# A change to a kernel

A Trainium2 kernel in raw Bass. Each change is traced through the code before it is run; then its result is given, and at the end why.

## The inputs

From the reference program:

~~~python
kernel_name = 'mk_vit_tower_postln_d1_tok_img1024_r4_4dbc27'
~~~

The reference program's inputs, by name, type and shape:

~~~text
x: float32 [8, 3, 256, 256]
L0_tok_scharr: float32 [2, 1, 3, 3]
L0_attn_Wq: float32 [256, 256]
L0_attn_bq: float32 [256]
L0_attn_Wk: float32 [256, 256]
L0_attn_bk: float32 [256]
L0_attn_Wv: float32 [256, 256]
L0_attn_bv: float32 [256]
L0_ffn_Wr: float32 [256, 8]
L0_ffn_W1: float32 [8, 256, 1024]
L0_ffn_W2: float32 [8, 1024, 256]
~~~

## The kernel

This version passes the check below. Parts that the changes do not touch are left out, as marked.

~~~python
from contextlib import ExitStack
import numpy as np
import concourse.bass as bass
from concourse import mybir
P = 128
ALU = mybir.AluOpType
ACT = mybir.ActivationFunctionType
AX_X = mybir.AxisListType.X
F32 = mybir.dt.float32
F32R = mybir.dt.float32r
BF16 = mybir.dt.bfloat16
U32 = mybir.dt.uint32
# ... lines 13 to 31 left out
):
    B, CH, S, D = x.shape
    E, _, F = W1.shape
    DC, SC, FC = D // P, S // P, F // P
    T = B * S
# ... lines 37 to 44 left out
    SCALE = float(D) ** -0.5
# ... lines 46 to 48 left out
    with ExitStack() as ctx:
        def sb(name, shape, dt=F32):
            return ctx.enter_context(nc.sbuf_tensor(name, shape, dt))
        def sem(name):
            return ctx.enter_context(nc.semaphore(name))
        bank = [ctx.enter_context(nc.psum_tensor(f"bank{i}", [P, 512], F32)) for i in range(8)]
        BIAS_OUT = 64
        ident = sb("ident", [P, P])
# ... lines 57 to 77 left out
        bias_dot = sb("bias_dot", [P, 1])
        VG, XG, VCOLS = D, D + E, D + 2 * E + 2
        side = sb("side", [P, DC, VCOLS - D])
# ... lines 81 to 97 left out
        wvT_hi, wvT_lo = halves(3 * DC * S + DC * D, DC, VCOLS)
        GRAY_AT = 3 * DC * S + DC * (D + VCOLS)
# ... lines 100 to 117 left out
        val = sb("val", [P, 2, SC, VCOLS - 2])
        gate_in = sb("gate_in", [P, 2, SC, E])
        gate = sb("gate", [P, SC, E])
        score = tokens_mem[:, 10 * D:12 * D].rearrange("p (c s) -> p c s", c=SC)
        nmax = sb("nmax", [P, SC])
        rowc = sb("rowc", [P, SC])
        nbias = sb("nbias", [P, SC])
        prob = sb("prob", [P, SC, S])
        psumr = sb("psumr", [P, 2, SC])
# ... lines 127 to 130 left out
        mv = sb("mv", [P, SC, 2])
        ve = sb("ve", [P, SC])
        nmean = sb("nmean", [P, SC])
# ... lines 134 to 146 left out
        onehots = sb("onehots", [P, B + 1, E], BF16)
# ... lines 148 to 170 left out
        def pick(b, s):
            return sums[:, s, :] if b == B - 1 else tokens_mem[:, s * CAP:(s + 1) * CAP]
# ... lines 173 to 190 left out
        late_probs_ready = sem("late_probs_ready")
        late_turned = sem("late_turned")
        late_probT_ready = sem("late_probT_ready")
        late_attn_done = sem("late_attn_done")
        pick_ready = sem("pick_ready")
        early_turned = sem("early_turned")
        blue_ready = sem("blue_ready")
        warm_ready = sem("warm_ready")
        wr_centred = sem("wr_centred")
# ... lines 200 to 205 stand in the diff
        bias_in = sem("bias_in")
        consts_in = sem("consts_in")
        attn_w_in = sem("attn_w_in")
        wv_in = sem("wv_in")
        still_ready = sem("still_ready")
        w_in = [sem(f"w_in{i}") for i in range(2)]
        pix_in = [sem(f"pix_in{i}") for i in range(2)]
        first_pix = sem("first_pix")
# ... lines 214 to 239 left out
        v_done = sem("v_done")
# ... lines 241 to 246 left out
        rowc_ready = sem("rowc_ready")
        scores_done = sem("scores_done")
        nmax_ready = sem("nmax_ready")
        nbias_ready = sem("nbias_ready")
# ... lines 251 to 253 left out
        attn_done = sem("attn_done")
# ... lines 255 to 262 left out
        onehot_ready = sem("onehot_ready")
# ... lines 264 to 267 left out
        w_lo_ready = sem("w_lo_ready")
# ... lines 269 to 283 left out
        L = B - 1
        @block.sync
        def _(sp):
# ... lines 287 to 291 left out
            def load_first(e):
                if e >= 2:
                    sp.wait_ge(w_lo_ready, 4 * (e - 1))
# ... lines 295 to 333 left out
            for i in range(B + 2):
# ... lines 335 to 337 left out
                if i + 4 < B:
# ... lines 339 to 347 left out
            for i in range(TR):
                sp.wait_ge(rows_out[i], 16 * SC * len(range(i, B, TR)))
# ... lines 350 to 364 left out
            for i in range(2):
                sp.wait_ge(lone_out[i], 16 * (B // 2))
                sp.wait_ge(z_out[i], 16 * NS * (E // 2))
        @block.gpsimd
        def _(pool):
            steps = [0]
            def step(ins):
                steps[0] += 1
                ins.then_inc(pool_step, 1)
# ... lines 374 to 388 left out
            link(pool.memset(ident[:, :], 0.0))
            pool.affine_select(out=ident[:, :], in_=ident[:, :], compare_op=ALU.not_equal, fill=1.0,
# ... lines 391 to 404 left out
                           allow_small_or_imprecise_dtypes=True))
            step(pool.iota(slot_index, pattern=[[1, CAP]], base=1, channel_multiplier=0,
                           allow_small_or_imprecise_dtypes=True))
            step(pool.iota(token_id[:, :], pattern=[[P, T // P]], base=0, channel_multiplier=1))
            settle()
            pool.memset(minus_half[:, 0:4], -0.5).then_inc(pool_const, 1)
            def scale_rows(b):
                pool.wait_ge(var_ready, b + 1)
# ... lines 413 to 418 stand in the diff
                if b >= TR:
                    pool.wait_ge(rows_out[b % TR], 16 * SC * (b // TR))
                step(pool.tensor_copy(trow[:, b % TR, :, D + 1:D + 2].bitcast(U32),
                                      token_id[:, SC * b:SC * b + SC].unsqueeze(2)))
            def scale_lone(b):
                link(pool.tensor_tensor(v2[:, :], rstd[:, b % 2], rstd[:, b % 2], ALU.mult))
                link(pool.tensor_tensor(v2n[:, :], v2[:, :], mv[:, :, 1], ALU.mult))
                link(pool.tensor_scalar(v2e[:, :], v2n[:, :], 1.0, EPS / 4, ALU.mult, ALU.add))
                if b >= 2:
                    pool.wait_ge(lone_ready, b - 1)
# ... lines 429 to 435 stand in the diff
                                   const_gate[:, :].unsqueeze(1).broadcast_to([P, SC, E]), ALU.add
                                   ).then_inc(gate_in_ready, 1)
            def tally(b):
                pool.wait_ge(onehot_ready, b + 1)
                if b >= 1:
                    pool.wait_ge(tallied, b)
                link(pool.tensor_tensor(onehots[:, b + 1, :], onehots[:, b, :], onehot[:, b % 2, 0, :], ALU.add))
                pool.tensor_tensor(onehots[:, b + 1, :], onehots[:, b + 1, :], onehot[:, b % 2, 1, :], ALU.add
# ... lines 444 to 458 left out
            def add_blue(b):
                pool.wait_ge(blue_ready, b - 1)
                pool.wait_ge(warm_ready, b - 1)
                pool.tensor_tensor(red[:, b % 2], red[:, b % 2], pix[:, b % 2, 2], ALU.add).then_inc(gray_ready, 1)
            def clear_spare_rows():
                pool.wait_ge(gray_ready, B)
# ... lines 465 to 468 left out
            for i in range(B):
# ... lines 470 to 477 left out
                if i + 2 < B:
# ... lines 479 to 488 left out
            def scale_out(e):
# ... lines 490 to 493 left out
                pool.tensor_tensor(ynmr[:, e % 2], ynmean[:, :], yrstd[:, e % 2], ALU.mult).then_inc(yrstd_ready, 1)
# ... lines 495 to 500 left out
            def scatter_out(e):
                if e == 0:
                    for i in range(2):
                        pool.wait_ge(lone_out[i], 16 * (B // 2))
# ... lines 505 to 533 left out
        def _(act):
            def scale_blue(b):
                act.wait_ge(pix_in[b % 2], 16 * (b // 2 + 1))
                act.activation(pix[:, b % 2, 2], pix[:, b % 2, 2], ACT.Copy, scale=GRAY[2] / GRAY[0]
                               ).then_inc(blue_ready, 1)
            def gray_high(b):
# ... lines 540 to 542 left out
                act.activation(gray_hi[:, b % 2, :, 1:D + 1], red[:, b % 2], ACT.Copy).then_inc(gray_hi_ready, 1)
            def band_high(dx):
                act.wait_ge(band_ready, 2 * (dx + 1))
                act.activation(band_hi[:, dx], band[:, dx], ACT.Copy).then_inc(band_hi_ready, 1)
# ... lines 547 to 552 left out
            def tokens_high(b):
                if b >= 2:
                    act.wait_ge(scores_done, b - 1)
                for c in range(DC):
                    act.wait_ge(xT_ready, DC * b + c + 1)
                    act.activation(xT_hi[:, b % 2, c, :], xT[:, b % 2, c, :], ACT.Copy).then_inc(xT_hi_ready, 1)
            def project_keys(b):
                act.wait_ge(y_done, b + 1)
                if b >= 1:
                    act.wait_ge(scores_done, b)
                for c in range(DC):
                    ins = act.activation(yT_hi[:, c, :], bank[3][:, c * S:(c + 1) * S], ACT.Identity,
                                         bias=key_bias[:, c:c + 1])
                ins.then_inc(yT_hi_ready, 1)
            def project_values(b):
                act.wait_ge(v_done, b + 1)
                if b >= 2:
                    act.wait_ge(attn_done, b - 1)
# ... lines 571 to 576 stand in the diff
                for s in range(SC):
                    ins = act.activation(rowc[:, s:s + 1], bank[s][:, VCOLS - 2:VCOLS - 1], ACT.Identity,
                                         bias=bias_dot[:, 0:1], scale=SCALE)
                ins.then_inc(rowc_ready, 1)
            def probs(b):
                if b >= 1:
                    act.wait_ge(pT_done, b)
                for s in range(SC):
                    n = (s + 1) * P
                    act.wait_ge(nbias_ready, SC * b + s + 1)
# ... lines 587 to 603 stand in the diff
                act.wait_ge(pT_done, b + 1)
                if b >= 1:
                    act.wait_ge(attn_done, b)
                act.activation(probT[:, :], bank[7][:, 0:S + P], ACT.Copy).then_inc(probT_ready, 1)
            def norm_rows(b):
                act.wait_ge(rstd_ready, b + 1)
                if b >= TR:
                    act.wait_ge(rows_out[b % TR], 16 * SC * (b // TR))
                for s in range(SC):
                    act.activation(trow[:, b % TR, s, 0:D], resid[:, b % 2, s, :], ACT.Identity,
                                   bias=nmr[:, b % 2, s:s + 1], scale=rstd[:, b % 2, s:s + 1]).then_inc(t_ready, 1)
            def norm_lone(b):
# ... lines 616 to 619 left out
                for s in range(SC):
                    ins = act.activation(lone[:, b % 2, s, :], trow[:, b % TR, s, 0:D], ACT.Copy,
                                         scale=lone_scale[:, b % 2, s:s + 1])
                ins.then_inc(lone_ready, 1)
            def route_exp(b):
# ... lines 625 to 628 left out
                for s in range(SC):
                    ins = act.activation(lexp[:, s, :], lsub[:, s, :], ACT.Exp, scale=rstd[:, b % 2, s:s + 1],
                                         accum_out=lsum[:, s:s + 1])
                ins.then_inc(lexp_ready, 1)
            def split_high(n):
                e, k = divmod(n, 4)
                c = slice(k * PIECE, (k + 1) * PIECE)
                act.wait_ge(w_in[e % 2], 32 * (e // 2 + 1))
                if e >= 2:
                    act.wait_ge(h_used, FC * (e - 1))
                act.activation(w_hi[:, e % 2, c], w_raw[:, e % 2, c], ACT.Copy).then_inc(w_hi_ready, 1)
# ... lines 640 to 642 left out
            act.activation(still_row[:, :], one_row[:, :], ACT.Copy).then_inc(still_row_ready, 1)
            act.wait_ge(scaled_ready, 1)
            act.wait_ge(mask_ready, 1)
            for dx in range(1, TAPS):
                for f in range(2):
                    tap = f * TAPS * TAPS + dx
                    ins = act.activation(band[:, dx, f, :], tap_mask[:, 0], ACT.Copy, scale=half_taps[:, tap:tap + 1])
# ... lines 650 to 654 left out
            act.activation(gray_hi[:, 0, 0, 1:D + 1], red[:, 0, 0], ACT.Copy).then_inc(first_gray_ready, 1)
            act.wait_ge(gray_ready, 1)
            act.activation(gray_hi[:, 0, 1, 1:D + 1], red[:, 0, 1], ACT.Copy).then_inc(gray_hi_ready, 1)
            act.wait_ge(setup_mm, 3)
            for c in range(DC):
                ins = act.activation(wvT_hi[:, c, 0:D], bank[2][:, c * D:(c + 1) * D], ACT.Copy)
            ins.then_inc(wv_hi_ready, 1)
            for c in range(DC):
                edges(0, c)
            tokens_high(0)
            act.wait_ge(setup_ev, 1)
            for i in range(B):
                if 1 <= i < L:
                    gray_high(i + 1)
# ... lines 669 to 682 stand in the diff
                edges(i + 1, 0)
                if i == L - 1:
                    split_high(1)
                if i >= 1:
                    route_exp(i - 1)
                prob_t(i)
                edges(i + 1, 1)
# ... lines 690 to 697 stand in the diff
            route_exp(L)
            split_high(2)
            def ein_t(e):
                if e >= 2:
                    act.wait_ge(h_done, FC * (e - 1))
                for c, b in enumerate((3, 7) if e else (0, 1)):
                    act.wait_ge(einT_done, DC * e + c + 1)
                    act.activation(einT_hi[:, e % 2, c, :], bank[b][:, 0:CAP], ACT.Copy).then_inc(einT_hi_ready, 1)
            def hidden(e, j):
# ... lines 707 to 711 left out
            def store_sums(e):
                if e >= 1:
                    act.wait_ge(turned, e)
                for c in range(DC):
# ... lines 716 to 718 left out
                        act.wait_ge(h_used, FC * (e + 1))
                    act.activation(sums[:, c, :], bank[SUM_BANKS[c]][:, 0:CAP], ACT.Copy).then_inc(sum_ready, 1)
            def norm_out(e):
                act.wait_ge(yrstd_ready, e + 1)
                if e >= 2:
                    act.wait_ge(z_out[e % 2], 16 * NS * (e // 2))
                for j, (_, n) in enumerate(SLOTS):
                    ins = act.activation(z[0:n, e % 2, j, :], y[0:n, e % 2, j, :], ACT.Identity,
# ... lines 727 to 736 stand in the diff
                    if e == 1 and j == 6:
                        norm_lone(L)
                    if e >= 1 and j == 1:
                        store_sums(e - 1)
                    if e >= 2 and j == 2:
                        norm_out(e - 2)
                    if e + 1 < E:
                        if j in (3, 4, 7):
                            split_high(4 * (e + 1) + (3, 4, 7).index(j))
                        if j == 5:
                            ein_t(e + 1)
        @block.vector
        def _(dve):
            steps = [0]
            def step(ins):
                steps[0] += 1
                ins.then_inc(dve_step, 1)
# ... lines 754 to 758 left out
            def make_gray(b):
                dve.wait_ge(pix_in[b % 2], 16 * (b // 2 + 1))
                link(dve.scalar_tensor_tensor(red[:, b % 2], pix[:, b % 2, 1], GRAY[1] / GRAY[0], pix[:, b % 2, 0],
                                              ALU.mult, ALU.add))
                dve.scalar_tensor_tensor(red[:, b % 2], pix[:, b % 2, 2], GRAY[2] / GRAY[0], red[:, b % 2],
                                         ALU.mult, ALU.add).then_inc(gray_ready, 1)
            def red_and_green(b):
                dve.wait_ge(pix_in[b % 2], 16 * (b // 2 + 1))
                dve.scalar_tensor_tensor(red[:, b % 2], pix[:, b % 2, 1], GRAY[1] / GRAY[0], pix[:, b % 2, 0],
                                         ALU.mult, ALU.add).then_inc(warm_ready, 1)
# ... lines 769 to 772 left out
            def make_band(dx):
                if dx == 0:
                    for f in range(2):
                        tap = f * TAPS * TAPS
                        step(dve.tensor_scalar(band[:, 0, f, :], tap_mask[:, 0], half_taps[:, tap:tap + 1], None,
                                               ALU.mult))
# ... lines 779 to 781 left out
                for dy in range(1, TAPS):
                    for f in range(2):
                        tap = (f * TAPS + dy) * TAPS + dx
                        ins = dve.scalar_tensor_tensor(band[:, dx, f, :], tap_mask[:, dy], half_taps[:, tap:tap + 1],
                                                       band[:, dx, f, :], ALU.mult, ALU.add)
# ... lines 787 to 795 left out
            dve.tensor_scalar(half_taps[:, :], bank[4][:, 0:TAP_COLS], 0.5 * GRAY[0], None, ALU.mult).then_inc(scaled_ready, 1)
# ... lines 797 to 802 left out
            link(dve.scalar_tensor_tensor(red[:, 0, 0], pix[:, 0, 1, 0], GRAY[1] / GRAY[0], pix[:, 0, 0, 0],
                                          ALU.mult, ALU.add))
            dve.scalar_tensor_tensor(red[:, 0, 0], pix[:, 0, 2, 0], GRAY[2] / GRAY[0], red[:, 0, 0],
                                     ALU.mult, ALU.add).then_inc(gray_top_ready, 1)
            dve.wait_ge(pix_in[0], 16)
            link(dve.scalar_tensor_tensor(red[:, 0, 1], pix[:, 0, 1, 1], GRAY[1] / GRAY[0], pix[:, 0, 0, 1],
                                          ALU.mult, ALU.add))
            dve.scalar_tensor_tensor(red[:, 0, 1], pix[:, 0, 2, 1], GRAY[2] / GRAY[0], red[:, 0, 1],
                                     ALU.mult, ALU.add).then_inc(gray_ready, 1)
# ... lines 812 to 816 left out
            def tokens(b, c):
# ... lines 818 to 820 left out
                dve.tensor_tensor(xT[:, b % 2, c, :], edges_abs[:, c, 0, :], edges_abs[:, c, 1, :], ALU.add
# ... lines 822 to 826 left out
            def split_low(n):
                e, k = divmod(n, 4)
                c = slice(k * PIECE, (k + 1) * PIECE)
                dve.wait_ge(w_hi_ready, n + 1)
                dve.tensor_tensor(w_lo[:, e % 2, c], w_raw[:, e % 2, c], w_hi[:, e % 2, c].bitcast(F32),
                                  ALU.subtract).then_inc(w_lo_ready, 1)
            def residual_in(b, s):
# ... lines 834 to 837 left out
                ins = dve.tensor_tensor(xb[:, b % 2, s, :], bank[2][:, s * D:(s + 1) * D], bvb[:, :], ALU.add)
                step(ins) if s < SC - 1 else ins.then_inc(xb_ready, 1)
            def keys_low(b):
                dve.wait_ge(yT_hi_ready, b + 1)
                for c in range(DC):
                    ins = dve.scalar_tensor_tensor(yT_lo[:, c, :], bank[3][:, c * S:(c + 1) * S],
                                                   key_bias[:, c:c + 1], yT_hi[:, c, :].bitcast(F32),
                                                   ALU.add, ALU.subtract)
                    if c < DC - 1:
                        step(ins)
                ins.then_inc(yT_ready, 1)
            def softmax_max(b):
                dve.wait_ge(scores_done, b + 1)
# ... lines 851 to 863 stand in the diff
                for s in range(SC):
                    n = (s + 1) * P
                    dve.tensor_tensor_reduce(score[:, s, 0:n], bank[6][:, s * S:s * S + n],
                                             causal[:, S - n:S], -SCALE, -MASKED, ALU.add, ALU.min,
                                             nmax[:, s:s + 1]).then_inc(nmax_ready, 1)
                dve.wait_ge(rowc_ready, b + 1)
                for s in range(SC):
                    dve.wait_ge(nmax_ready, SC * b + s + 1)
                    dve.tensor_scalar(nbias[:, s:s + 1], nmax[:, s:s + 1], rowc[:, s:s + 1], rowc[:, s:s + 1],
                                      ALU.subtract, ALU.add).then_inc(nbias_ready, 1)
            def softmax_sum(b):
                if b == L:
                    dve.wait_ge(late_probs_ready, SC)
                else:
                    dve.wait_ge(probs_ready, b + 1)
                step(dve.reciprocal(rinv[:, b % 2, :], psumr[:, b % 2, :]))
            def residual(b):
                dve.wait_ge(attn_done, b + 1)
                settle()
                dve.wait_ge(xb_ready, b + 1)
                if b >= 2:
                    dve.wait_ge(t_ready, SC * (b - 1))
                for s, at in enumerate((7, 5)):
                    dve.scalar_tensor_tensor(resid[:, b % 2, s, :], bank[at][:, 0:D],
                                             rinv[:, b % 2, s:s + 1], xb[:, b % 2, s, :], ALU.mult, ALU.add
                                             ).then_inc(resid_ready, 1)
            def late_residual():
# ... lines 891 to 893 left out
                for n, (s, at) in enumerate(((1, 5), (0, 7))):
                    dve.wait_ge(attn_done if n else late_attn_done, L + 1 if n else 1)
                    dve.scalar_tensor_tensor(resid[:, L % 2, s, :], bank[at][:, 0:D],
                                             rinv[:, L % 2, s:s + 1], xb[:, L % 2, s, :], ALU.mult, ALU.add
# ... lines 898 to 900 left out
            def moments(b):
                if b < L:
                    for s in range(SC):
                        dve.wait_ge(resid_ready, SC * b + s + 1)
                        step(dve.bn_stats(stats[:, s, :], resid[:, b % 2, s, :]))
                if b >= 1:
                    dve.wait_ge(lone_scale_ready, b)
                settle()
# ... lines 909 to 915 stand in the diff
                dve.wait_ge(gate_in_ready, b + 1)
                settle()
                for s, at in enumerate((7, 5)):
                    step(dve.scalar_tensor_tensor(gate[:, s, :], bank[at][:, VG:VG + E], rinv[:, b % 2, s:s + 1],
                                                  gate_in[:, b % 2, s, :], ALU.mult, ALU.add))
                settle()
                link(dve.tensor_reduce(lmax[:, :], gate[:, :, :], AX_X, ALU.max))
                for s in range(SC):
                    step(dve.scalar_tensor_tensor(hrank[:, s, :], gate[:, s, :], lmax[:, s:s + 1], rank[:, s, :],
                                                  ALU.is_equal, ALU.mult))
# ... lines 926 to 939 left out
            def compare(b):
# ... lines 941 to 943 left out
                step(dve.tensor_tensor(mine[:, b % 2], onehot[:, b % 2], count, ALU.mult))
                if b < L - 1:
                    step(dve.tensor_scalar(base[:, :], best[:, b % 2], -float(CAP), float(E * CAP - 1),
                                           ALU.mult, ALU.add))
# ... lines 948 to 952 left out
            def add_places(b):
                if b >= L - 1:
                    step(dve.tensor_scalar(base[:, :], best[:, b % 2], -float(CAP), float(E * CAP - 1),
                                           ALU.mult, ALU.add))
                step(dve.tensor_reduce(place[:, :], mine[:, b % 2], AX_X, ALU.add))
            def number(b):
                settle()
                step(dve.tensor_scalar(over[:, :], place[:, :], float(CAP), float(NOWHERE), ALU.is_gt, ALU.mult))
                step(dve.tensor_tensor(basep[:, :], base[:, :], place[:, :], ALU.add))
# ... lines 962 to 964 left out
                dve.tensor_tensor(slot[:, b % TR, :], basep[:, :], over[:, :], ALU.add).then_inc(slot_ready, 1)
            dve.wait_ge(setup_mm, 2)
            key_banks = bank[3], bank[6]
            for c in range(DC):
                step(dve.tensor_copy(side[:, c, 2 * E:VCOLS - D], key_banks[c][:, D:D + 1].broadcast_to([P, 2])))
            step(dve.tensor_copy(key_bias[:, :], bank[4][:, 0:DC]))
            step(dve.tensor_scalar(bias_dot[:, :], bank[4][:, 2 * DC:2 * DC + 1], SCALE, None, ALU.mult))
# ... lines 972 to 994 left out
            link(dve.tensor_copy(wvT_hi[:, :, D:VCOLS], side[:, :, :]))
            dve.tensor_tensor(wvT_lo[:, :, D:VCOLS], side[:, :, :], wvT_hi[:, :, D:VCOLS].bitcast(F32),
# ... lines 997 to 999 left out
            for i in range(L):
# ... lines 1001 to 1007 left out
                if i >= 1:
                    residual(i - 1)
# ... lines 1010 to 1015 left out
                    compare(i - 1)
                    add_places(i - 1)
                    number(i - 1)
                softmax_sum(i)
                if i + 2 < B:
                    red_and_green(i + 2)
                else:
                    split_low(0)
                tokens(i + 1, 0)
# ... lines 1025 to 1036 stand in the diff
            moments(L - 1)
            compare(L - 1)
            softmax_sum(L)
            add_places(L - 1)
            late_residual()
            moments(L)
            route(L)
            factor(L - 1)
            number(L - 1)
            compare(L)
# ... lines 1047 to 1052 stand in the diff
                    ins = dve.tensor_tensor(einT_lo[:, e % 2, c, :], bank[b][:, 0:CAP],
                                            einT_hi[:, e % 2, c, :].bitcast(F32), ALU.subtract)
                    ins.then_inc(einT_ready, 1)
            def hidden(e, j):
                n = FC * e + j
                dve.wait_ge(h_hi_ready, n + 1)
                hi, lo = hidden_halves(n)
                dve.scalar_tensor_tensor(lo, hidden_bank(n)[:, 0:CAP], 0.0, hi.bitcast(F32), ALU.max, ALU.subtract
                                         ).then_inc(h_ready, 1)
            def expert_out(e):
                if e >= 2:
                    dve.wait_ge(z_ready, e - 1)
                dve.wait_ge(turned, e + 1)
                if e == 0:
                    dve.wait_ge(ein_in[0], 64)
                for j, (_, n) in enumerate(SLOTS):
                    at, o = TURNED[j]
                    dve.scalar_tensor_tensor(y[0:n, e % 2, j, :], bank[at][0:n, o:o + D],
                                             ein[0:n, e, j, D:D + 1], ein[0:n, e, j, 0:D],
                                             ALU.mult, ALU.add).then_inc(y_ready, 1)
            def expert_stats(e):
                for j, (_, n) in enumerate(SLOTS):
                    dve.wait_ge(y_ready, NS * e + j + 1)
                    step(dve.bn_stats(ystats[0:n, j, :], y[0:n, e % 2, j, :]))
            def expert_var(e):
# ... lines 1078 to 1080 left out
                for j, (_, n) in enumerate(SLOTS):
                    step(dve.bn_aggr(ymv[0:n, j, :], ystats[0:n, j, :]))
                settle()
                if e < E - 2:
                    step(dve.tensor_scalar(ynmean[:, :], ymv[:, :, 0], -1.0, None, ALU.mult))
                    settle()
                dve.tensor_scalar(yve[:, :], ymv[:, :, 1], EPS, None, ALU.add).then_inc(yvar_ready, 1)
            def norm_late(e, j):
                n = SLOTS[j][1]
# ... lines 1090 to 1100 stand in the diff
                        if j == (7 if e < E - 1 else 3):
                            expert_stats(e - 1)
                        if j == (7 if e < E - 1 else 4):
                            expert_var(e - 1)
                        if e == E - 1 and j == 5:
                            dve.wait_ge(yrstd_ready, e)
                            dve.wait_ge(z_out[(e - 1) % 2], 16 * NS * ((e - 1) // 2))
                            for i in range(NS):
                                norm_late(e - 1, i)
                    if e + 1 < E:
                        if j in (4, 6):
                            split_low(4 * (e + 1) + (j - 4) // 2)
                        if j == 5:
                            ein_t(e + 1)
            e = E - 1
            dve.wait_ge(z_out[e % 2], 16 * NS * (e // 2))
            for j, (_, n) in enumerate(SLOTS):
                dve.wait_ge(last_done, j + 1)
                dve.scalar_tensor_tensor(y[0:n, e % 2, j, :], bank[LAST_BANKS[j]][0:n, 0:D],
                                         ein[0:n, e, j, D:D + 1], ein[0:n, e, j, 0:D],
                                         ALU.mult, ALU.add).then_inc(y_ready, 1)
# ... lines 1122 to 1124 left out
                dve.tensor_scalar(yve[:, j:j + 1], ymv[:, j, 1:2], EPS, None, ALU.add).then_inc(yvar_ready, 1)
# ... lines 1126 to 1128 left out
        def _(pe):
# ... lines 1130 to 1134 left out
            def setup_keys():
                pe.wait_ge(attn_w_in, 16 * 2)
                pe.wait_ge(key_bias_in, 16)
                for c, to in enumerate((bank[3], bank[6])):
# ... lines 1139 to 1153 left out
            def setup_values():
                pe.wait_ge(pool_const, 1)
                pe.wait_ge(wv_in, 16)
                for c in range(DC):
                    for k in range(DC):
                        ins = pe.transpose(bank[2][:, c * D + k * P:c * D + (k + 1) * P],
                                           wv[:, k, c * P:(c + 1) * P], ident[:, :])
# ... lines 1161 to 1178 left out
            def convolve(b, c, terms=range(3), rows=range(SC)):
                if 0 in terms and b >= 1:
                    pe.wait_ge(gray_hi_ready, b + 1)
                    pe.wait_ge(rowc_ready, b)
                acc = bank[c][:, :].rearrange("p (f s) -> p f s", f=2)
                halves = (gray_hi, band_hi), (gray_lo, band_hi), (gray_hi, band_lo)
                for t in terms:
# ... lines 1186 to 1190 left out
                    for s in rows:
# ... lines 1192 to 1200 left out
                if 2 in terms and SC - 1 in rows:
                    ins.then_inc(conv_done, 1)
            def project_keys(b):
                if b >= 1:
                    pe.wait_ge(yT_ready, b)
                for t, (half, of_x) in enumerate(((wqk_hi, xT_hi), (wqk_lo, xT_hi), (wqk_hi, xT_lo))):
# ... lines 1207 to 1213 left out
                                            of_x[:, b % 2, k, :], start=(t == c == k == 0),
                                            stop=(t == 2 and k == DC - 1), skip_group_check=True)
                ins.then_inc(y_done, 1)
            def tokens_as_rows(b):
                if b >= 1:
                    pe.wait_ge(xb_ready, b)
                for c in range(DC):
                    pe.wait_ge(xT_ready, DC * b + c + 1)
                    for s in range(SC):
# ... lines 1223 to 1233 stand in the diff
                                      (wvT_hi[:, k, :], wvT_lo[:, k, :]), k == 0, k == DC - 1)
                ins.then_inc(v_done, 1)
            def scores(b):
                if b >= 1:
                    pe.wait_ge(nmax_ready, SC * b)
                pe.wait_ge(yT_hi_ready, b + 1)
                for t, (half, of_x) in enumerate(((yT_hi, xT_hi), (yT_hi, xT_lo), (yT_lo, xT_hi))):
                    if t == 2:
# ... lines 1242 to 1249 left out
            def prob_t(b):
# ... lines 1251 to 1254 left out
                pe.transpose(bank[7][:, 0:P], prob[:, 0, 0:P], ident[:, :])
                pe.transpose(bank[7][:, P:2 * P], prob[:, 1, 0:P], ident[:, :])
                pe.transpose(bank[7][:, 2 * P:3 * P], prob[:, 1, P:2 * P], ident[:, :]).then_inc(pT_done, 1)
            def attend(b):
                pe.wait_ge(probT_ready, b + 1)
                pe.matmul(bank[7][:, 0:XG], probT[:, 0:P], val[:, b % 2, 0, 0:XG], start=True, stop=True)
                pe.matmul(bank[5][:, 0:XG], probT[:, P:2 * P], val[:, b % 2, 0, 0:XG], start=True, stop=False)
                pe.matmul(bank[5][:, 0:XG], probT[:, 2 * P:3 * P], val[:, b % 2, 1, 0:XG], start=False, stop=True
                          ).then_inc(attn_done, 1)
# ... lines 1264 to 1291 left out
                    convolve(0, c, (0,), (s,))
                if s == 0:
                    setup_values()
            for t in (1, 2):
                for c in range(DC):
                    convolve(0, c, (t,))
            setup_gate()
            pe.wait_ge(setup_ev, 1)
# ... lines 1300 to 1307 stand in the diff
                    convolve(i + 1, 0)
                    convolve(i + 1, 1, (0, 1))
                    prob_t(i)
                    convolve(i + 1, 1, (2,))
                    attend(i)
                    tokens_as_rows(i + 1)
            keep_warm(4)
            def late_prob_t():
                pe.wait_ge(late_probs_ready, 1)
                pe.wait_ge(resid_ready, SC * L)
# ... lines 1318 to 1330 stand in the diff
            late_prob_t()
            late_attend()
            def place(b):
                for c in range(DC):
                    for s in range(SC):
                        pe.wait_ge(pick_ready, SC * (b - L + 1) + s + 1)
                        pe.wait_ge(t_ready, SC * b + s + 1)
                        ins = pe.matmul(bank[c][:, 0:CAP], trow[:, b % TR, s, c * P:(c + 1) * P], pick(b, s),
                                        start=False, stop=(b == L and s == SC - 1),
                                        skip_group_check=True)
# ... lines 1341 to 1347 stand in the diff
                    for j, (o, _) in enumerate(SLOTS):
                        ins = pe.matmul(bank[c][:, o:o + P], ein[:, 0, j, c * P:(c + 1) * P], ident[:, :],
                                        start=(j == 0), stop=False, is_transpose=True, skip_group_check=True)
                ins.then_inc(early_turned, 1)
            early_turn()
            place(L - 1)
            count(L)
            place(L)
            def ein_t(e):
                pe.wait_ge(ein_in[e], 16 if e < E - 1 else 32)
                pe.wait_ge(einT_ready, DC * e)
                for c, b in enumerate((3, 7)):
                    for j, (o, _) in enumerate(SLOTS):
                        ins = pe.transpose(bank[b][:, o:o + P], ein[:, e, j, c * P:(c + 1) * P], ident[:, :])
# ... lines 1362 to 1373 stand in the diff
                                  (einT_hi[:, e % 2, k, :], einT_lo[:, e % 2, k, :]), k == 0, k == DC - 1)
                if DC - 1 in parts:
                    ins.then_inc(h_done, 1)
            def wait_hidden(e, j):
                pe.wait_ge(h_ready, FC * e + j + 1)
                if j % 4 == 0:
                    pe.wait_ge(w_lo_ready, 4 * e + 3 + j // 4)
            def halves_of_hidden(n, cols):
# ... lines 1382 to 1384 left out
            def expert_out(e, j):
                n = FC * e + j
                wait_hidden(e, j)
                w = DC * F + j * D
                for c in range(DC):
                    if j == 0 and e >= 1:
                        pe.wait_ge(sum_ready, DC * (e - 1) + c + 1)
                    ins = product(bank[SUM_BANKS[c]][:, 0:CAP], halves_of_second(e, w + c * P, w + (c + 1) * P),
                                  halves_of_hidden(n, slice(0, CAP)), j == 0, j == FC - 1)
                    if j == FC - 1 and c < DC - 1:
                        ins.then_inc(chunk_done, 1)
                ins.then_inc(h_used, 1)
            def turn_out(e):
# ... lines 1398 to 1400 left out
                for i, (o, m) in enumerate(SLOTS):
                    to, at = TURNED[i]
                    for c in range(DC):
                        ins = pe.transpose(bank[to][0:m, at + c * P:at + (c + 1) * P], sums[:, c, o:o + m],
                                           ident[:, :])
# ... lines 1406 to 1409 left out
                ins = product(bank[LAST_BANKS[i]][0:m, 0:D], halves_of_hidden(FC * (E - 1) + j, slice(o, o + m)),
                              halves_of_second(E - 1, w, w + D), j == 0, j == FC - 1)
                if j == FC - 1:
                    ins.then_inc(last_done, 1)
            for k in range(DC):
                for j in range(3):
                    hidden(0, j, (k,))
            for e in range(E):
# ... lines 1418 to 1431 stand in the diff
            last_tile(0, FC - 2)
            for j in range(3):
                last_tile(1, j)
            wait_hidden(E - 1, FC - 1)
            last_tile(0, FC - 1)
            for j in range(3, FC):
                last_tile(1, j)
            pe.wait_ge(sum_ready, DC * (E - 1))
            for j in range(FC):
# ... lines 1441 to 1444 left out
def kernel(**inputs):
# ... lines 1446 to 1455 left out
    for i, (shape, dtype) in enumerate(_OUTS):
# ... lines 1457 to 1462 left out
~~~

## The check

Each version is built for the chip and then run in the instruction-level simulator with its race detector on. The run must end, and the outputs must be finite and agree with the reference within bounds. A version can fail by a data race, a semaphore race, a deadlock, NaN or inf, wrong values, a read of memory that it has not written, or a refusal by the build. The simulator fills memory that was never written with NaN and refuses most reads of bytes that still belong to an earlier tile.

## Change 1, to the kernel above

~~~diff
--- before.py
+++ after.py
@@ -200,6 +200,7 @@
         gate_in_ready = sem("gate_in_ready")
         tallied = sem("tallied")
         row_ready = sem("row_ready")
+        late_values_ready = sem("late_values_ready")
         taps_spread = sem("taps_spread")
         scaled_ready = sem("scaled_ready")
         part_ready = sem("part_ready")
@@ -413,6 +414,8 @@
                 if b >= 2:
                     pool.wait_ge(t_ready, SC * (b - 1))
                     pool.wait_ge(lexp_ready, b - 1)
+                if b == L:
+                    step(pool.tensor_scalar(nmean[:, :], mv[:, :, 0], -1.0, 0.0, ALU.mult, ALU.add))
                 link(pool.tensor_tensor(rstd[:, b % 2], ve[:, :], minus_half[:, 0:SC], ALU.pow))
                 pool.tensor_tensor(nmr[:, b % 2], nmean[:, :], rstd[:, b % 2], ALU.mult).then_inc(rstd_ready, 1)
             def number_rows(b):
@@ -429,7 +432,10 @@
                 pool.tensor_tensor(lone_scale[:, b % 2], v2e[:, :], minus_half[:, 0:SC], ALU.pow
                                    ).then_inc(lone_scale_ready, 1)
             def gate_tokens(b):
-                pool.wait_ge(rowc_ready, b + 1)
+                if b == L:
+                    pool.wait_ge(late_values_ready, SC)
+                else:
+                    pool.wait_ge(rowc_ready, b + 1)
                 if b >= 2:
                     pool.wait_ge(onehot_ready, b - 1)
                 pool.tensor_tensor(gate_in[:, b % 2], val[:, b % 2, :, XG:XG + E],
@@ -571,6 +577,13 @@
                     act.wait_ge(gate_in_ready, b - 1)
                 for s in range(SC):
                     act.activation(val[:, b % 2, s, :], bank[s][:, 0:VCOLS - 2], ACT.Copy)
+            def late_values(s):
+                act.activation(val[:, L % 2, s, :], bank[s][:, 0:VCOLS - 2], ACT.Copy).then_inc(late_values_ready, 1)
+            def late_constant(s):
+                act.wait_ge(v_done, L + SC - s)
+                act.wait_ge(nbias_ready, SC * L)
+                act.activation(rowc[:, s:s + 1], bank[s][:, VCOLS - 2:VCOLS - 1], ACT.Identity,
+                               bias=bias_dot[:, 0:1], scale=SCALE).then_inc(rowc_ready, 1)
             def row_constant(b):
                 if b >= 1:
                     act.wait_ge(nbias_ready, SC * b)
@@ -587,17 +600,17 @@
                     ins = act.activation(prob[:, s, 0:n], score[:, s, 0:n], ACT.Exp, bias=nbias[:, s:s + 1],
                                          scale=-1.0, accum_out=psumr[:, b % 2, s:s + 1])
                 ins.then_inc(probs_ready, 1)
-            def late_probs():
+            def late_probs(n, s):
                 act.wait_ge(pT_done, L)
-                for n, s in enumerate((1, 0)):
-                    act.wait_ge(nbias_ready, SC * L + n + 1)
-                    act.activation(prob[:, s, 0:(s + 1) * P], score[:, s, 0:(s + 1) * P], ACT.Exp,
-                                   bias=nbias[:, s:s + 1], scale=-1.0, accum_out=psumr[:, L % 2, s:s + 1]
-                                   ).then_inc(late_probs_ready, 1)
+                act.wait_ge(nbias_ready, SC * L + n + 1)
+                act.activation(prob[:, s, 0:(s + 1) * P], score[:, s, 0:(s + 1) * P], ACT.Exp,
+                               bias=nbias[:, s:s + 1], scale=-1.0, accum_out=psumr[:, L % 2, s:s + 1]
+                               ).then_inc(late_probs_ready, 1)
             def late_prob_t():
                 act.wait_ge(pT_done, L + 1)
                 act.wait_ge(attn_done, L)
                 act.activation(probT[:, P:3 * P], bank[7][:, P:3 * P], ACT.Copy).then_inc(probT_ready, 1)
+            def late_prob_t_top():
                 act.wait_ge(late_turned, 1)
                 act.activation(probT[:, 0:P], bank[3][:, 0:P], ACT.Copy).then_inc(late_probT_ready, 1)
             def prob_t(b):
@@ -669,14 +682,14 @@
                 project_keys(i)
                 if i == 0:
                     gray_high(1)
+                if i == L:
+                    break
                 project_values(i)
                 row_constant(i)
                 if i + 2 < B:
                     scale_blue(i + 2)
-                elif i < L:
+                else:
                     split_high(0)
-                if i == L:
-                    break
                 if i >= 2:
                     norm_lone(i - 2)
                 probs(i)
@@ -690,8 +703,16 @@
                 tokens_high(i + 1)
                 if i >= 1:
                     norm_rows(i - 1)
-            late_probs()
+            act.wait_ge(attn_done, L - 1)
+            act.wait_ge(gate_in_ready, L - 1)
+            late_constant(1)
+            late_values(1)
+            late_constant(0)
+            late_probs(0, 1)
+            late_values(0)
             late_prob_t()
+            late_probs(1, 0)
+            late_prob_t_top()
             norm_rows(L - 1)
             route_exp(L - 1)
             norm_rows(L)
@@ -727,10 +748,11 @@
                                          bias=ynmr[0:n, e % 2, j:j + 1], scale=yrstd[0:n, e % 2, j:j + 1])
                 ins.then_inc(z_ready, 1)
             ein_t(0)
+            split_high(3)
             for e in range(E):
                 for j in range(FC):
                     hidden(e, j)
-                    if j == 0:
+                    if j == 0 and e >= 1:
                         split_high(4 * e + 3)
                     if e == 0 and j in (2, 6):
                         norm_lone(L - 2 if j == 2 else L - 1)
@@ -851,13 +873,13 @@
                 if b >= 1:
                     dve.wait_ge(probs_ready, b)
                 if b == L:
-                    dve.wait_ge(rowc_ready, b + 1)
                     for n, s in enumerate((1, 0)):
                         m = (s + 1) * P
                         dve.tensor_tensor_reduce(score[:, s, 0:m], bank[6][:, s * S:s * S + m],
                                                  causal[:, S - m:S], -SCALE, -MASKED, ALU.add, ALU.min,
                                                  nmax[:, s:s + 1]).then_inc(nmax_ready, 1)
                         dve.wait_ge(nmax_ready, SC * b + n + 1)
+                        dve.wait_ge(rowc_ready, b + n + 1)
                         dve.tensor_scalar(nbias[:, s:s + 1], nmax[:, s:s + 1], rowc[:, s:s + 1], rowc[:, s:s + 1],
                                           ALU.subtract, ALU.add).then_inc(nbias_ready, 1)
                     return
@@ -909,7 +931,8 @@
                 for s in range(SC):
                     step(dve.bn_aggr(mv[:, s, :], stats[:, s, :]))
                 settle()
-                step(dve.tensor_scalar(nmean[:, :], mv[:, :, 0], -1.0, None, ALU.mult))
+                if b < L:
+                    step(dve.tensor_scalar(nmean[:, :], mv[:, :, 0], -1.0, None, ALU.mult))
                 dve.tensor_scalar(ve[:, :], mv[:, :, 1], EPS, None, ALU.add).then_inc(var_ready, 1)
             def route(b):
                 dve.wait_ge(attn_done, b + 1)
@@ -1025,12 +1048,10 @@
                 if i >= 1:
                     factor(i - 1)
                 tokens(i + 1, 1)
-                if i == L - 1:
-                    split_low(1)
                 tokens_low(i + 1)
             route(L - 1)
+            residual(L - 1)
             keys_low(L)
-            residual(L - 1)
             residual_in(L, 0)
             residual_in(L, 1)
             softmax_max(L)
@@ -1047,6 +1068,7 @@
             add_places(L)
             number(L)
             factor(L)
+            split_low(1)
             def ein_t(e):
                 for c, b in enumerate((3, 7) if e else (0, 1)):
                     dve.wait_ge(einT_hi_ready, DC * e + c + 1)
@@ -1090,11 +1112,14 @@
                 dve.tensor_scalar(z[0:n, e % 2, j, :], y[0:n, e % 2, j, :], ymv[0:n, j, 0:1],
                                   yrstd[0:n, e % 2, j:j + 1], ALU.subtract, ALU.mult).then_inc(late_z_ready, 1)
             ein_t(0)
+            split_low(2)
             for e in range(E):
                 for j in range(FC):
                     hidden(e, j)
-                    if j in (0, 1):
+                    if j in (0, 1) and e >= 1:
                         split_low(4 * e + 2 + j)
+                    if j == 2 and e == 0:
+                        split_low(3)
                     if e >= 1:
                         if j == (3 if e < E - 1 else 2):
                             expert_out(e - 1)
@@ -1223,11 +1248,11 @@
                         ins = pe.transpose(bank[2][:, s * D + c * P:s * D + (c + 1) * P],
                                            xT[:, b % 2, c, s * P:(s + 1) * P], ident[:, :])
                 ins.then_inc(xnat_done, 1)
-            def project_values(b):
+            def project_values(b, rows=range(SC)):
                 if b == 0:
                     pe.wait_ge(setup_ev, 2)
                 pe.wait_ge(xT_ready, DC * (b + 1))
-                for s in range(SC):
+                for s in rows:
                     t = slice(s * P, (s + 1) * P)
                     for k in range(DC):
                         ins = product(bank[s][:, 0:VCOLS], (xT_hi[:, b % 2, k, t], xT_lo[:, b % 2, k, t]),
@@ -1300,8 +1325,10 @@
             tokens_as_rows(0)
             for i in range(B):
                 project_keys(i)
-                project_values(i)
+                project_values(i, range(SC) if i < L else (1,))
                 scores(i)
+                if i == L:
+                    project_values(i, (0,))
                 if i >= 1:
                     count(i - 1)
                 if i < L:
@@ -1318,13 +1345,13 @@
                 pe.wait_ge(onehot_ready, L)
                 pe.transpose(bank[7][:, P:2 * P], prob[:, 1, 0:P], ident[:, :])
                 pe.transpose(bank[7][:, 2 * P:3 * P], prob[:, 1, P:2 * P], ident[:, :]).then_inc(pT_done, 1)
-                pe.wait_ge(late_probs_ready, 2)
-                pe.transpose(bank[3][:, 0:P], prob[:, 0, 0:P], ident[:, :]).then_inc(late_turned, 1)
             def late_attend():
                 pe.wait_ge(probT_ready, L + 1)
                 pe.matmul(bank[5][:, 0:XG], probT[:, P:2 * P], val[:, L % 2, 0, 0:XG], start=True, stop=False)
                 pe.matmul(bank[5][:, 0:XG], probT[:, 2 * P:3 * P], val[:, L % 2, 1, 0:XG], start=False, stop=True
                           ).then_inc(late_attn_done, 1)
+                pe.wait_ge(late_probs_ready, 2)
+                pe.transpose(bank[3][:, 0:P], prob[:, 0, 0:P], ident[:, :]).then_inc(late_turned, 1)
                 pe.wait_ge(late_probT_ready, 1)
                 pe.matmul(bank[7][:, 0:XG], probT[:, 0:P], val[:, L % 2, 0, 0:XG], start=True, stop=True
                           ).then_inc(attn_done, 1)
@@ -1341,7 +1368,8 @@
                     if b == L:
                         ins.then_inc(einT_done, 1)
             def early_turn():
-                pe.wait_ge(rowc_ready, B)
+                pe.wait_ge(rowc_ready, B + 1)
+                pe.wait_ge(late_values_ready, SC)
                 pe.wait_ge(ein_in[0], 32)
                 pe.wait_ge(spare_rows_ready, 1)
                 for c in range(DC):
@@ -1362,12 +1390,11 @@
                     ins.then_inc(einT_done, 1)
             def hidden(e, j, parts=range(DC)):
                 n = FC * e + j
-                if j == 0:
-                    pe.wait_ge(w_lo_ready, 4 * e + 2)
                 if n >= 4:
                     pe.wait_ge(h_ready, n - 1)
                 for k in parts:
                     if j == 0:
+                        pe.wait_ge(w_lo_ready, 4 * e + (k + 1 if e == 0 else DC))
                         pe.wait_ge(einT_ready, DC * e + k + 1)
                     w = slice(k * F + j * P, k * F + (j + 1) * P)
                     ins = product(hidden_bank(n)[:, 0:CAP], (w_hi[:, e % 2, w], w_lo[:, e % 2, w]),
@@ -1418,14 +1445,18 @@
                 for j in range(FC):
                     if e or j > 2:
                         hidden(e, j)
-                    if j == 5 and e + 1 < E:
+                    if j == 5 and 0 < e < E - 1:
                         ein_t(e + 1)
                     n = FC * e + j - 2
                     if n >= FC * (E - 1):
                         wait_hidden(e, j - 2)
                         last_tile(0, j - 2)
-                    elif n >= 0:
+                    elif n >= 1:
+                        if n == 1:
+                            expert_out(0, 0)
                         expert_out(n // FC, n % FC)
+                    if j == 5 and e == 0:
+                        ein_t(1)
                     if j == 2 and e >= 1:
                         turn_out(e - 1)
             wait_hidden(E - 1, FC - 2)
~~~

### Trace

1. Diff in order.
 - New semaphore `late_values_ready`.
 - Pool `scale_rows(L)` computes `nmean` from `mv`; DVE `moments` skips that for b == L.
 - Pool `gate_tokens(L)` waits on `late_values_ready`, not `rowc_ready`.
 - ACT gains `late_values(s)` (bank[s] to `val[:, L % 2, s]`) and `late_constant(s)` (bank[s] to `rowc[:, s]`). `late_probs` is split per row and `late_prob_t` is split in two.
 - The ACT loop breaks at i == L after `project_keys`. `split_high(3)` moves to after `ein_t(0)`.
 - DVE `softmax_max(L)` waits on `rowc_ready` per row. `residual(L-1)` moves ahead of `keys_low(L)`. `split_low(1)`, (2) and (3) move.
 - PE `project_values(L)` is split: row 1, scores, row 0. The bank 3 transpose moves into `late_attend`. `early_turn` waits for B + 1. `hidden` waits per k. `expert_out(0, 0)` and `ein_t(1)` come later.

2. Counts of `rowc_ready` and `v_done`. `row_constant(b)` runs for b = 0..L-1, one increment each, giving L. `late_constant(1)` gives L+1 and `late_constant(0)` gives L+2 = B+1. DVE waits `b + n + 1`: L+1 before using `rowc[:, 1]` (n=0, s=1), and L+2 before `rowc[:, 0]`. `early_turn` waits B+1. On PE each call of `project_values` increments `v_done` once: L after i < L, L+1 after row 1, L+2 after row 0. ACT waits `L + SC - s`, with SC = 2: L+1 for s=1, L+2 for s=0. Row and count match.

3. Is bank 0 or 1 read while PE writes it? During `late_constant(1)` and `late_values(1)` ACT reads bank[1] while PE may be writing bank[6] (scores) or bank[0] (row 0). Those are different banks, so no collision. Bank 0 is read only after L+2. `early_turn`, the next printed writer of both banks, waits `rowc_ready` B+1 and `late_values_ready` SC, so all four reads are complete. The banks used by `count` and `keep_warm` are left out; `early_turn` itself is closed.

4. Overwriting `val[:, L % 2]` and `rowc`. The old readers of that `val` slot are `attend(L-2)` and `gate_tokens(L-2)`. ACT waits `attn_done, L - 1` and `gate_in_ready, L - 1`, which are exactly those. For `rowc`, `late_constant` waits `nbias_ready, SC * L`, the last DVE read for L-1. While DVE reads column 1, ACT writes column 0, which is disjoint.

5. Who sees the new `val`? Pool waits for both `late_values` increments. PE `late_attend` waits `probT_ready, L + 1`, raised by ACT `late_prob_t`, which follows `late_values(1)` and `late_values(0)` on the FIFO ACT queue. The last matmul, through `late_probT_ready`, is later still.

6. Deadlock around the late attention, by hand.
 - PE: keys(L), row 1, scores (needs `yT_ready`), row 0, `count(L-1)`, then `late_prob_t` waiting for `late_probs_ready` 1.
 - ACT: `project_keys(L)`, constant 1, values 1, constant 0, then `nbias_ready` 2L+1.
 - DVE: `route(L-1)`, `residual(L-1)` (needs `attn_done` L, given by `attend(L-1)` before PE's keys(L)), `keys_low(L)`, then max row 1, rowc L+1, nbias 2L+1, max row 0, rowc L+2, nbias 2L+2.

 ACT then does probs row 1 and values 0, and waits `pT_done` L+1. PE's two transposes supply that, needing `resid_ready` 2L and `onehot_ready` L, both from DVE work before `softmax_max(L)`. ACT raises `probT_ready`; PE runs the bank 5 matmuls and waits `late_probs_ready` 2. ACT's `late_probs(1, 0)` needs only nbias 2L+2. Then `late_turned`, `late_prob_t_top`, and the last matmul. Every wait finds its producer ahead.

7. Does Pool block this chain? `gate_tokens(L)` now waits for values 0, which needs nbias 2L+1. DVE's work before that needs `gate_in_ready` L (batch L-1) and `t_ready` SC*(L-2) (batch L-3), both produced by Pool before batch L. Pool's loop order is partly left out, but the printed dependencies point backwards.

8. Bank 3, bank 7 and `probT`. The transpose into bank[3] follows `scores(L)`, whose t == 2 terms read `yT_lo`, made by the DVE read of bank 3; that step's wait lies in left-out lines, but the same order held and the transpose only moved later. Bank[7][0:XG] is written after `late_probT_ready`, which follows ACT's copy of bank[7] P:3P. `probT[:, 0:P]` is overwritten after `attn_done, L`. Bank 5's old readers, `residual(L-1)` and `route(L-1)`, are covered by `resid_ready` and `onehot_ready`.

9. `nmean` on Pool. `mv` is written and settled by DVE before `var_ready`, and Pool waits `b + 1`. The new `step` is followed by `link(... rstd ...)`; `link` and `settle` bodies are left out, but the passing code relies on `link` to order `rstd` before `nmr`, and a `pool_step` wait there counts the new step as well. Could the cores disagree? The hazard between cores that the Trainium skill's GPSIMD page gives is a read of partitions another core wrote in the preceding Pool instruction; here each partition stays on its own core. Operands are SBUF, shape [P, 2], immediates -1.0 and 0.0: legal, and the value is unchanged. DVE's last `nmean` write (L-1) precedes `var_ready` L, so there is no cross-engine overwrite.

10. Weight pieces. w = k*F + j*P, and the second matrix starts at DC*F. Four pieces of (DC*F + FC*D)/4 with D = DC*P, DC = 2 and F = FC*P give PIECE = F. So k=0 needs piece 0 and k=1 piece 1: the wait `k + 1` for e = 0 is exact; later experts wait 4e+2.
 - ACT order: 0, 1 (i = L-1), 2, 3, then 4, 5, 6, 7.
 - DVE order: 0, 1 after `factor(L)`, 2 after `ein_t(0)`, 3 at j == 2, 4 and 5 at j = 4 and 6, 6 and 7 at e = 1.

 The order stays increasing, so counts name pieces correctly. `expert_out(0, 0)` waits 3 and `expert_out(0, 4)` waits 4, both supplied.

11. Could the earlier writes of pieces 2 and 3 land on aliased attention operands? The layout is left out. `split_high(3)` and `split_low(2)` both follow `ein_t(0)`, hence `einT_done`, which PE raises after all attention matmuls. The other concern is a sync load gated on `v_done` or scores; those lines are left out and the diff does not touch them.

12. PE expert loop. e=0, j=2: n=0, nothing. j=3: n=1, `expert_out(0,0)` then (0,1). j=4: (0,2). j=5: (0,3), then `ein_t(1)`. Each product is issued once. `hidden(0,3)` has no `h_ready` wait (n < 4), so PE reaches `expert_out(0,0)` even if ACT waits on `h_used`. `hidden(0,4)` needs `h_ready` 3, after `h_used` is already 2. ACT's `ein_t(1)` follows `hidden(0,5)`; PE needs `h_ready` 4 to get there, produced earlier. For 0 < e < E-1 the old place remains, and no expert is missed.

13. Weighing: no printed line yields a fault. The riskiest new access is PE's rewrite of banks 0 and 1 after the split value reads, closed by `pe.wait_ge(late_values_ready, SC)` with `rowc_ready, B + 1`. The remaining risk lies in left-out sync waits and memory aliasing, chiefly reads of the value weights after `scores(L)`. The forecast is a pass.

Verdict before the run: it passes the check (chance of passing: 83 in 100).

### Result

The version passed the check. It also gave the right result on a Trainium2 chip.

## Why change 1 passed

A near version failed with a data race:

~~~text
RaceCondition: Single-core race (core 0)
READ(val) without proper synchronization with prior op WRITE(val) which is Activation instruction #165, but this READ is only synchronized with Activation instructions through #163.
Prior Instruction I-952 : ACT Activation out=[dt.float32@val_set+544:[[1088, 128], [1, 272]]] in=[dt.float32@bank0_set:[[512, 128], [1, 272]], 0, 1, 0] func=ActivationFunctionType.Copy 
Current Instruction I-408 :  PL TensorTensor wait:S[onehot_ready]>=6 out=[dt.float32@gate_in_set+16:[[32, 128], [1, 16]]] in=[dt.float32@val_set+808:[[1088, 128], [272, 2], [1, 8]], dt.float32@const_gate_set:[[8, 128], [0, 2], [1, 8]]] op=AluOpType.add  update:S[gate_in_ready]++1
~~~

From that version to this one:

~~~diff
--- before.py
+++ after.py
@@ -201,4 +201,5 @@
         tallied = sem("tallied")
         row_ready = sem("row_ready")
+        late_values_ready = sem("late_values_ready")
         taps_spread = sem("taps_spread")
         scaled_ready = sem("scaled_ready")
@@ -432,5 +433,8 @@
                                    ).then_inc(lone_scale_ready, 1)
             def gate_tokens(b):
-                pool.wait_ge(rowc_ready, b + (1 if b < L else SC))
+                if b == L:
+                    pool.wait_ge(late_values_ready, SC)
+                else:
+                    pool.wait_ge(rowc_ready, b + 1)
                 if b >= 2:
                     pool.wait_ge(onehot_ready, b - 1)
@@ -575,5 +579,5 @@
                     act.activation(val[:, b % 2, s, :], bank[s][:, 0:VCOLS - 2], ACT.Copy)
             def late_values(s):
-                act.activation(val[:, L % 2, s, :], bank[s][:, 0:VCOLS - 2], ACT.Copy)
+                act.activation(val[:, L % 2, s, :], bank[s][:, 0:VCOLS - 2], ACT.Copy).then_inc(late_values_ready, 1)
             def late_constant(s):
                 act.wait_ge(v_done, L + SC - s)
@@ -1366,4 +1370,5 @@
             def early_turn():
                 pe.wait_ge(rowc_ready, B + 1)
+                pe.wait_ge(late_values_ready, SC)
                 pe.wait_ge(ein_in[0], 32)
                 pe.wait_ge(spare_rows_ready, 1)
~~~

The weakest place is the Pool read of `val` in `gate_tokens(L)`. For the last batch ACT runs `late_constant(0)`, `late_probs(0, 1)`, then `late_values(0)`. So a full `rowc_ready` count says that the row constants and the copy of `val` row 1 between them are done, and nothing about the copy of row 0, which comes later. In earlier batches `project_values` comes before `row_constant`, so `rowc_ready` at `b + 1` covered the copies.

The near version waited for `rowc_ready` at `L + SC` and its `late_values` raised nothing. The diff above shows this, and the message shows the result. The write at `val_set+544` is slot 1, row 0 (2 × 272 elements per slot), copied from `bank0_set`: `late_values(0)`, ACT #165. The read at `val_set+808` starts 264 elements later, at XG, for both rows. `onehot_ready` at 6 is `b - 1`, so b = 7 = L. Synchronization through #163 fits `late_constant(0)`, with one `late_probs` between.

Here each copy carries `.then_inc(late_values_ready, 1)` and Pool waits `pool.wait_ge(late_values_ready, SC)`, so both rows are complete first. The deciding rule, from the message and the code, is that a compute instruction's increment covers that instruction and the earlier compute of its engine, not a later instruction.

The trace in hindsight. The forecast was right. Step 5 decided it: "Pool waits for both `late_values` increments" is the exact order that the near version lacked.

Step 7 is false in "both produced by Pool": `gate_in_ready` is raised by Pool, but `t_ready` is raised by ACT in `norm_rows`; for `SC * (L - 2)` that means batches through L-3.

Step 9 guessed at `link` and `settle`, step 8 at a left-out `scores` wait, step 10 at PIECE, and steps 7 and 11 at Pool's loop and the memory layout. The pass settles these for the simulator's run, and the chip gave the right result too.

To carry over. When a late path moves a copy behind the instruction whose semaphore used to cover it, check each reader of the copied buffer for a wait on an increment raised by the copy itself or by a later compute instruction of that queue.
